# A change to a kernel

A Trainium2 kernel in raw Bass. Each change is traced through the code before it is run; then its result is given, and at the end why.

## The inputs

From the reference program:

~~~python
kernel_name = 'mk_vit_tower_d1_tok_img768_r4_bb1511'
~~~

The reference program's inputs, by name, type and shape:

~~~text
x: float32 [16, 3, 96, 96]
L0_tok_ln1_w: float32 [768]
L0_tok_ln1_b: float32 [768]
L0_tok_W: float32 [768, 192]
L0_tok_b: float32 [192]
L0_tok_ln2_w: float32 [192]
L0_tok_ln2_b: float32 [192]
L0_tok_cls: float32 [1, 192]
L0_tok_pos: float32 [37, 192]
L0_attn_gamma: float32 [192]
L0_attn_W_in: float32 [384, 192]
L0_attn_b_in: float32 [384]
L0_attn_conv_w: float32 [384, 4]
L0_attn_A: float32 [384, 16]
L0_attn_Bp: float32 [384, 16]
L0_attn_C: float32 [384, 16]
L0_attn_W_out: float32 [192, 384]
L0_attn_b_out: float32 [192]
L0_ffn_moe0_W1: float32 [192, 768]
L0_ffn_moe0_b1: float32 [768]
L0_ffn_moe0_W2: float32 [768, 192]
L0_ffn_moe0_b2: float32 [192]
L0_ffn_A1_W: float32 [5, 192, 768]
L0_ffn_A1_b: float32 [5, 768]
L0_ffn_A2_W: float32 [5, 768, 192]
L0_ffn_A2_b: float32 [5, 192]
L0_ffn_G_W: float32 [6, 192, 2]
L0_ffn_mids: int32 [64]
~~~

## The kernel

This version passes the check below. Parts that the changes do not touch are left out, as marked.

~~~python
import concourse.bass as bass
from concourse import mybir
from contextlib import ExitStack
def vit_tower_kernel(nc, x, ln1_w, ln1_b, tok_W, tok_b, ln2_w, ln2_b, cls, pos,
                     gamma, W_in, b_in, conv_w, A, Bp, C, W_out, b_out,
                     m0_W1, m0_b1, m0_W2, m0_b2, A1_W, A1_b, A2_W, A2_b, G_W, out):
    F32 = mybir.dt.float32
    ALU = mybir.AluOpType
    ACT = mybir.ActivationFunctionType
    AX = mybir.AxisListType
    MUL, ADD, SUB = ALU.mult, ALU.add, ALU.subtract
    NB, NC, IMG, _ = x.shape
    P = 16
    NH = NW = IMG // P
    BH = NB * NH
    D = tok_W.shape[1]
    DH = D // 2
    T = NH * NW + 1
    NT = NB * T
    E = W_in.shape[0]
    ET = E // 128
    NST = A.shape[1]
    DC = conv_w.shape[1]
    NCLS = 6
    CT = NCLS * NB
# ... lines 26 to 29 left out
    HB = 8
    H2 = P // HB
    KC = NC * H2
    EPS5, EPS6 = 1e-5, 1e-6
    SPLIT = 19 * NB
    PTILES = [(0, 128), (128, 128), (256, 128), (384, PT - 384)]
    HALF = [(0, 256), (256, PT - 256)]
    NLO, NHI = 3, 2
    PE_TAPS = [0, 2, 4, 7, 9, 12, 14, 17, 19, 22, 25, 28, 31, 34]
    PE_PARTS = [4, 3, 1, 1, 1, 1, 1]
    VE_TAPS = [k for k in range(T) if k not in PE_TAPS]
# ... lines 41 to 47 stand in the diff
            return ctx.enter_context(nc.sbuf_tensor(name, shape, F32))
        def within(area, offset, shape):
            n = 1
            for d in shape[1:]:
                n *= d
            v = area[0:shape[0], offset:offset + n]
            if len(shape) > 2:
                names = "abcd"[:len(shape) - 1]
                v = v.rearrange(f"p ({' '.join(names)}) -> p {' '.join(names)}",
                                **{k: d for k, d in zip(names[1:], shape[2:])})
            return v
        def sem(name):
            return ctx.enter_context(nc.semaphore(name))
# ... lines 61 to 67 stand in the diff
        hid = within(pixel_area, 0, [128, M, PT])
        hid_lo = within(pixel_area, M * PT, [CT, HID])
        hid_hi = within(pixel_area, M * PT + HID, [128, HID])
        line_area = sb("line_area", [128, NEXP * M * D])
        xr = within(line_area, 0, [BH, KC, NW, 128])
        A2_sb = within(line_area, 0, [128, NEXP, M, D])
        xT_area = sb("xT_area", [128, KC * NW * BH])
        xT = within(xT_area, 0, [128, KC, NW, BH])
        h3 = within(xT_area, 0, [128, 5, D])
        h3b = within(xT_area, 5 * D, [128, 5, D])
        x4 = within(xT_area, 10 * D, [128, 5, D])
        hid_cls = within(xT_area, 15 * D, [128, M, CT])
        diag_area = sb("diag_area", [128, NDG * ET * 128])
# ... lines 81 to 89 stand in the diff
        o = within(Wp_area, 0, [128, 4, D])
        W_area = sb("W_area", [128, KC * D])
        W_sb = within(W_area, 0, [128, H2, NC, D])
        W2_sb = within(W_area, 0, [128, M, D])
# ... lines 94 to 100 stand in the diff
        cw = sb("cw", [128, ET, DC])
        sq = sb("sq", [128, 6, ET * NST])
        Gk = sb("Gk", [128, T, ET])
        Kk = sb("Kk", [128, T, ET])
        ktmp = sb("ktmp", [128, DC, T, ET])
        ln2w_bc = sb("ln2w_bc", [BH, D])
        ln2b_bc = sb("ln2b_bc", [BH, D])
        posb = sb("posb", [BH, NW, D])
        bout_bc = sb("bout_bc", [128, D])
        m0b2_bc = sb("m0b2_bc", [128, D])
        cls_sb = sb("cls_sb", [NB, D])
        pos0_sb = sb("pos0_sb", [NB, D])
# ... lines 113 to 120 stand in the diff
        rs2 = sb("rs2", [BH, NW])
# ... lines 122 to 133 stand in the diff
        Wout_sb = sb("Wout_sb", [DH, 2, E])
        WinT = sb("WinT", [DH + 1, 2, E])
        WoutT = sb("WoutT", [128, ET, D])
        xnT = sb("xnT", [DH + 1, 2, NT])
# ... lines 138 to 157 left out
        g_p = sb("g_p", [CT, 2])
        g_m = sb("g_m", [CT, 2])
        gate = sb("gate", [CT, 2])
        oc1 = sb("oc1", [CT, D])
# ... lines 162 to 169 stand in the diff
        s_rw = sem("s_rw")
        l_rc = sem("l_rc")
        l_rp = sem("l_rp")
        s_out = sem("s_out")
        pool_step = sem("pool_step")
        ident_ready = sem("ident_ready")
        const_ready = sem("const_ready")
        posb_ready = sem("posb_ready")
# ... lines 178 to 189 stand in the diff
        rc_ready = sem("rc_ready")
        xs_ready = sem("xs_ready")
        ycls_ready = sem("ycls_ready")
        y_ready = sem("y_ready")
        h3_ready = sem("h3_ready")
        x4_ready = sem("x4_ready")
# ... lines 196 to 210 stand in the diff
        x_pix = x_sb.rearrange("p c (y n w) -> p c y n w", y=P, n=NW)
        WO_BANK = [6, 1, 5, 7]
# ... lines 213 to 234 stand in the diff
                         pos[1:T].rearrange("(n w) d -> n (w d)", w=NW).unsqueeze(0).broadcast_to(
                             [NB, NH, NW * D])).then_inc(l_pos, 16)
            for hh in range(2):
                sp.dma_start(gamma_col[:, hh:hh + 1], gamma[hh * DH:(hh + 1) * DH].unsqueeze(1)).then_inc(l_gamma, 16)
            sp.dma_start(Win_sb[:, :, :], W_in.rearrange("(e p) d -> p e d", p=128)).then_inc(l_Win, 16)
            sp.dma_start(WinT[DH:DH + 1, 0, :], b_in.unsqueeze(0)).then_inc(l_Win, 16)
            sp.dma_start(Wout_sb[:, :, :], W_out.rearrange("(h p) e -> p h e", p=DH)).then_inc(l_Wout, 16)
# ... lines 242 to 244 left out
            for a in range(NEXP):
                sp.dma_start(A1_sb[0:DH, a], A1_W[a].rearrange("(h p) f -> p h f", p=DH)).then_inc(l_A1, 16)
            sp.dma_start(A1_sb[DH:DH + 1, :, 0, :], A1_b.unsqueeze(0)).then_inc(l_A1, 16)
            sp.dma_start(A2b_row[:, :, :], A2_b.unsqueeze(0)).then_inc(l_A2b, 16)
            sp.dma_start(bout_bc[:, :], b_out.partition_broadcast(128)).then_inc(l_bc, 16)
            sp.dma_start(m0b2_bc[:, :], m0_b2.partition_broadcast(128)).then_inc(l_bc, 16)
            sp.dma_start(W1_sb[0:DH, :, :], m0_W1.rearrange("(h p) f -> p h f", p=DH)).then_inc(l_W1, 16)
            sp.dma_start(W1_sb[DH:DH + 1, 0, :], m0_b1.unsqueeze(0)).then_inc(l_W1, 16)
            sp.wait_ge(t_x, KC)
            sp.dma_start(W2_sb[:, :, :], m0_W2.rearrange("(m p) d -> p m d", p=128)).then_inc(l_W2, 16)
            for a in range(NEXP):
                sp.dma_start(A2_sb[:, a], A2_W[a].rearrange("(m p) d -> p m d", p=128)).then_inc(l_A2, 16)
            r_rows = r_dram.rearrange("(t b) d -> t b d", b=NB)
            sp.wait_ge(r_ready, 1)
            sp.dma_start(r_rows[0], r[0:NB, NW, :]).then_inc(s_rw, 16)
            for nw in range(NW):
                sp.wait_ge(r_ready, nw + 2)
                sp.dma_start(r_rows[1 + nw:T:NW].rearrange("n b d -> b n d"), r[:, nw, :]).then_inc(s_rw, 16)
            sp.wait_ge(s_rw, 16 * (NW + 1))
            sp.dma_start(r_tok[0:CT, 4, :], r_dram[0:CT]).then_inc(l_rc, 16)
            sp.dma_start(r_tok[:, 0:3, :], r_dram[CT:CT + 384].rearrange("(j p) d -> p j d", p=128)
                         ).then_inc(l_rp, 16)
            sp.dma_start(r_tok[0:PTILES[3][1], 3, :], r_dram[CT + 384:NT]).then_inc(l_rp, 16)
            o_rows = out.rearrange("b t d -> t b d")
            sp.wait_ge(oc_ready, 1)
            sp.dma_start(o_rows[0:NCLS], oc[:, :]).then_inc(s_out, 16)
            for j, (c0, n) in enumerate(PTILES):
                t0 = NCLS + c0 // NB
                sp.wait_ge(o_ready, j + 1)
                sp.dma_start(o_rows[t0:t0 + n // NB], o[0:n, j, :]).then_inc(s_out, 16)
            sp.wait_ge(s_out, 16 * 5)
        @block.gpsimd
        def _(pool):
            g = nc.gpsimd
            n_step = [0]
            def step(ins):
# ... lines 281 to 303 stand in the diff
                                     ssm[:, 2].rearrange("p e n -> p (e n)"), MUL))
            pool.wait_ge(pool_step, k)
            k = step(g.tensor_tensor(powr[:, 1, :], powr[:, 0, :], sA, MUL))
            base, cur, i = sA, 2, 0
            while cur < T:
                k = step(g.tensor_tensor(sq[:, i, :], base, base, MUL))
                pool.wait_ge(pool_step, k)
# ... lines 311 to 319 left out
            pool.wait_ge(l_pos, 16)
            pool.wait_ge(l_ln2, 32)
            g.tensor_tensor(posb[:, :, :], posb[:, :, :], ln2b_bc[:, :].unsqueeze(1).broadcast_to([BH, NW, D]),
                            ADD).then_inc(posb_ready, 1)
            for j in range(2):
# ... lines 325 to 330 stand in the diff
                    g.tensor_scalar(diag[:, i, e, :], ident[:, :], Kk[:, k, e:e + 1], 1.0, MUL, MUL
                                    ).then_inc(diag_ready, 1)
                if i == 3:
# ... lines 334 to 342 left out
            for j, (c0, n) in enumerate(PTILES):
                g.tensor_tensor(r_tok[0:n, j, :], r_tok[0:n, j, :], bout_bc[0:n, :], ADD).then_inc(rtok_ready, 1)
# ... lines 345 to 349 left out
            for j, (c0, n) in enumerate(PTILES):
                g.tensor_tensor(h3b[0:n, j, :], h3[0:n, j, :], m0b2_bc[0:n, :], ADD).then_inc(h3b_ready, 1)
        @block.scalar
        def _(act):
# ... lines 354 to 361 stand in the diff
                copy(xr[:, i].rearrange("p n (y w) -> p n y w", y=HB),
                     x_pix[:, c, hh * HB:(hh + 1) * HB].rearrange("p y n w -> p n y w")).then_inc(xr_ready, 1)
            def put_xT(i):
                b0 = 2 * (i % 2)
                act.wait_ge(t_x, i + 1)
                copy(xT[:, i].rearrange("p (g n) q -> p g (n q)", g=2), ps[:, b0:b0 + 2, 0:3 * BH]
# ... lines 368 to 437 stand in the diff
                copy(x_par[0:DH, hh, :, 0:CT // 2].rearrange("p j (i b) -> p j i b", b=NB),
                     ps[0:DH, 6, hh * CT:(hh + 1) * CT].rearrange("p (i j b) -> p j i b", j=2, b=NB)
                     ).then_inc(x4T_ready, 1)
            act.wait_ge(gmax_ready, 1)
            a_.activation(g_e[:, :], g_d[:, :], ACT.Exp).then_inc(gexp_ready, 1)
# ... lines 443 to 454 left out
            for q in range(2):
                act.wait_ge(t_thi, q + 1)
                for j in range(2):
                    copy(hid_cls[:, M2 * q:M2 * (q + 1)].rearrange("p m (i j b) -> p m i j b", j=2, b=NB)[:, :, :, j],
                         ps[:, 6 + q, 0:M2 * 128].rearrange("p (m j t) -> p m j t", m=M2, j=2)[:, :, j, 0:CT // 2]
                         .rearrange("p m (i b) -> p m i b", b=NB)).then_inc(hcls_ready, 1)
            act.wait_ge(t_dnpar, 1)
            copy(o_par[:, :], ps[:, 5, 0:D]).then_inc(opar_ready, 1)
            for j, (c0, n) in enumerate(PTILES):
                act.wait_ge(t_x4, j + 1)
                copy(x4T[0:DH, :, CT + c0:CT + c0 + n],
                     ps[0:DH, X4_BANK[j], 0:2 * n].rearrange("p (h t) -> p h t", h=2)).then_inc(x4T_ready, 1)
                if j % 2 == 0:
                    continue
                c0, n = HALF[j // 2]
                for m in range(M):
                    i = (j // 2) * M + m
                    act.wait_ge(t_up, i + 1)
                    a_.activation(hid[:, m, c0:c0 + n], ps[:, UP_BANK[i % 4], 0:n], ACT.Gelu).then_inc(hid_ready, 1)
        @block.vector
        def _(dve):
            v = nc.vector
            n_step = [0]
            def step(ins):
                n_step[0] += 1
                ins.then_inc(vec_step, 1)
                return n_step[0]
            v.memset(xnT[DH:DH + 1, 0, :], 1.0).then_inc(pads_ready, 1)
            v.memset(x4T[DH:DH + 1, 0, :], 1.0).then_inc(pads_ready, 1)
            v.memset(x_par[DH:DH + 1, 0, :, :], 1.0).then_inc(pads_ready, 1)
# ... lines 485 to 597 stand in the diff
                dst = Kk[:, :, :] if j == 0 else ktmp[:, j, j:T, :]
                k = step(v.tensor_tensor(dst, Gk[:, 0:T - j, :],
                                         cw[:, :, DC - 1 - j].unsqueeze(1).broadcast_to([128, T - j, ET]), MUL))
# ... lines 601 to 610 left out
            def tap(e, k, c0, c1, first):
                lo = max(c0, k * NB)
                dst, src = y[:, e, lo:c1], xp[:, e, lo - k * NB:c1 - k * NB]
                if first:
                    return v.tensor_scalar(dst, src, Kk[:, k, e:e + 1], None, MUL)
                dve.wait_ge(vec_step, last[e])
                return v.scalar_tensor_tensor(dst, src, Kk[:, k, e:e + 1], dst, MUL, ADD)
# ... lines 618 to 624 stand in the diff
                    else:
                        ins.then_inc(ycls_ready, 1)
            todo = list(VE_TAPS)
            def taps(n):
# ... lines 629 to 636 stand in the diff
                dve.wait_ge(*((t_woc, 1) if j == 4 else (t_wo, j + 1)))
                dve.wait_ge(rtok_ready, 1 if j == 4 else j + 2)
                v.tensor_tensor(h3[0:n, j, :], ps[0:n, bank, 0:D], r_tok[0:n, j, :], ADD).then_inc(h3_ready, 1)
                dve.wait_ge(h3_ready, 1 if j == 4 else j + 2)
                k = step(v.bn_stats(st4[0:n, j, :], h3[0:n, j, :]))
# ... lines 642 to 644 left out
                v.tensor_scalar(ve4[0:n, j:j + 1], ag4[0:n, j, 1:2], EPS5, None, ADD).then_inc(var4, 1)
# ... lines 646 to 655 left out
            dve.wait_ge(t_g, 1)
# ... lines 657 to 663 left out
            v.tensor_scalar(g_d[:, :], lg[:, :], g_mx[:, 0:1], None, SUB).then_inc(gmax_ready, 1)
            taps(VE_PARTS[3])
            dve.wait_ge(gexp_ready, 1)
# ... lines 667 to 694 left out
            for c0, n in HALF:
                for e in range(ET):
                    dve.wait_ge(t_y, e + 1)
                    dve.wait_ge(vec_step, last[e])
                    dst = y[:, e, CT + c0:CT + c0 + n]
                    v.tensor_tensor(dst, ps[:, Y_BANK[e], c0:c0 + n], dst, ADD).then_inc(y_ready, 1)
# ... lines 701 to 705 left out
            for j, (c0, n) in enumerate(PTILES):
                dve.wait_ge(t_dn, j + 1)
                dve.wait_ge(h3b_ready, j + 1)
                v.tensor_tensor(o[0:n, j, :], ps[0:n, WO_BANK[j], 0:D], h3b[0:n, j, :], ADD).then_inc(o_ready, 1)
        @block.tensor
        def _(pe):
            t = nc.tensor
            def mm(out_, lhsT, rhs, start, stop):
                return t.matmul(out_, lhsT, rhs, start=start, stop=stop, skip_group_check=True)
# ... lines 715 to 727 stand in the diff
                    pe.wait_ge(xT_ready, i - 1)
                for nw in range(NW):
                    ins = t.transpose(ps[:, 2 * (i % 2) + nw // 3, (nw % 3) * BH:(nw % 3 + 1) * BH],
                                      xr[:, i, nw, :], ident[0:BH, 0:BH])
# ... lines 732 to 750 stand in the diff
            product(1, every)
            turn(3)
            product(2, [0, 1])
            product(3, [0, 1])
            turn(4)
            product(2, [2, 3])
# ... lines 757 to 768 stand in the diff
                    ins = t.transpose(ps[0:DH, hh, e * 128:(e + 1) * 128], Win_sb[:, e, hh * DH:(hh + 1) * DH],
                                      ident[:, :])
                ins.then_inc(t_w, 1)
            pe.wait_ge(l_Wout, 16)
            for e in range(ET):
                for hh in range(2):
                    c0 = (e % 2) * D + hh * DH
                    ins = t.transpose(ps[:, 2 + e // 2, c0:c0 + DH], Wout_sb[:, hh, e * 128:(e + 1) * 128],
# ... lines 777 to 811 stand in the diff
                    i = todo.pop(0)
                    k = PE_TAPS[i]
# ... lines 814 to 820 stand in the diff
                        if i == NDG - 1:
                            ins.then_inc(t_y, 1)
            def project(cols, n, bank, done):
                for e in range(ET):
                    ins = mm(ps[0:n, bank, 0:D], y[:, e, cols:cols + n], WoutT[:, e, :], e == 0, e == ET - 1)
                ins.then_inc(done, 1)
            taps(PE_PARTS[0])
            pe.wait_ge(ycls_ready, ET)
            pe.wait_ge(wT_ready, 4)
# ... lines 830 to 835 left out
            ins.then_inc(t_x4c, 1)
            taps(PE_PARTS[2])
            pe.wait_ge(x4T_ready, 3)
# ... lines 839 to 842 left out
            ins.then_inc(t_g, 1)
# ... lines 844 to 895 left out
            for j, (c0, n) in enumerate(PTILES):
                pe.wait_ge(y_ready, ET * (1 + j // 2))
# ... lines 898 to 901 left out
            for q, (h0, hn) in enumerate(HALF):
                for j in (2 * q, 2 * q + 1):
# ... lines 904 to 910 left out
                    ins.then_inc(t_x4, 1)
                pe.wait_ge(x4T_ready, 3 + 2 * (q + 1))
# ... lines 913 to 947 left out
~~~

## The check

Each version is built for the chip and then run in the instruction-level simulator with its race detector on. The run must end, and the outputs must be finite and agree with the reference within bounds. A version can fail by a data race, a semaphore race, a deadlock, NaN or inf, wrong values, a read of memory that it has not written, or a refusal by the build. The simulator fills memory that was never written with NaN and refuses most reads of bytes that still belong to an earlier tile.

## Change 1, to the kernel above

~~~diff
--- before.py
+++ after.py
@@ -41,7 +41,7 @@
     VE_PARTS = [4, 2, 2, 6, 3]
     assert PE_TAPS[0] * NB <= CT and VE_TAPS[0] * NB <= CT
     NDG = len(PE_TAPS)
-    WARM = [8, 8]
+    WARM = [14, 6, 6, 6]
     ctx = ExitStack()
     with ctx:
         def sb(name, shape):
@@ -61,7 +61,7 @@
         ident = sb("ident", [128, 128])
         ones = sb("ones", [1, 64])
         sel01 = sb("sel01", [1, 2])
-        sel_rows = sb("sel_rows", [2, 2, 128])
+        eps5 = sb("eps5", [128, 1])
         neg_half = sb("neg_half", [128, 2])
         pixel_area = sb("pixel_area", [128, NC * P * IMG])
         x_sb = within(pixel_area, 0, [BH, NC, P * IMG])
@@ -81,9 +81,8 @@
         powr = within(diag_area, 0, [128, T, ET * NST])
         diag = within(diag_area, 0, [128, NDG, ET, 128])
         xp = sb("xp", [128, ET, NT])
-        tok_area = sb("tok_area", [128, 2 * NW * D])
-        ub = within(tok_area, 0, [BH, NW, D])
-        h = within(tok_area, NW * D, [BH, NW, D])
+        tok_area = sb("tok_area", [128, ET * NT])
+        h = within(tok_area, 0, [BH, NW, D])
         y = within(tok_area, 0, [128, ET, NT])
         Wp_area = sb("Wp_area", [128, KC * D])
         Wp = within(Wp_area, 0, [128, H2, NC, D])
@@ -94,7 +93,6 @@
         ln1_col = sb("ln1_col", [128, 2, H2, NC])
         tokb_row = sb("tokb_row", [1, D])
         fold_rows = sb("fold_rows", [2, D])
-        fold_bc = sb("fold_bc", [BH, 2, D])
         gamma_col = sb("gamma_col", [DH, 2])
         A2b_row = sb("A2b_row", [1, NEXP, D])
         ssm = sb("ssm", [128, 3, ET, NST])
@@ -113,8 +111,8 @@
         st1 = sb("st1", [BH, NW, NC, 6])
         ag1 = sb("ag1", [BH, NW, 2])
         ve1 = sb("ve1", [BH, NW])
-        rs1 = sb("rs1", [BH, NW])
-        nm1 = sb("nm1", [BH, NW])
+        ms1 = sb("ms1", [BH, NW, 2])
+        ms1T = sb("ms1T", [2, NW, BH])
         st2 = sb("st2", [BH, NW, 6])
         ag2 = sb("ag2", [BH, NW, 2])
         ve2 = sb("ve2", [BH, NW])
@@ -122,12 +120,9 @@
         h2 = sb("h2", [BH, NW + 1, D])
         st3 = sb("st3", [BH, NW + 1, 6])
         ag3 = sb("ag3", [BH, NW + 1, 2])
-        ve3 = sb("ve3", [BH, 2, NW + 1])
-        rs3 = sb("rs3", [BH, 2, NW + 1])
-        rms3 = sb("rms3", [BH, NW + 1])
-        sc3 = sb("sc3", [BH, NW + 1])
+        s3 = sb("s3", [BH, 2, NW + 1])
         one3 = sb("one3", [BH, NW + 1])
-        nm3 = sb("nm3", [BH, NW + 1])
+        mr3 = sb("mr3", [BH, NW + 1])
         xs = sb("xs", [BH, NW + 1, D])
         r = sb("r", [BH, NW + 1, D])
         Win_sb = sb("Win_sb", [128, ET, D])
@@ -162,8 +157,8 @@
         oc = sb("oc", [CT, D])
         ps = ctx.enter_context(nc.psum_tensor("ps", [128, 8, 512], F32))
         r_dram = nc.dram_tensor("r_scratch", [NT, D], F32).ap()
-        l_ln1, l_ssm, l_W, l_tokb, l_cls, l_ln2, l_pos = [sem(f"l_{n}") for n in (
-            "ln1", "ssm", "W", "tokb", "cls", "ln2", "pos")]
+        l_ln1, l_ssm, l_cw, l_W, l_tokb, l_cls, l_ln2, l_pos = [sem(f"l_{n}") for n in (
+            "ln1", "ssm", "cw", "W", "tokb", "cls", "ln2", "pos")]
         l_x = [sem(f"l_x{c}") for c in range(NC)]
         l_bc, l_Win, l_Wout, l_gamma, l_G, l_A1, l_A2, l_A2b, l_W1, l_W2 = [sem(f"l_{n}") for n in (
             "bc", "Win", "Wout", "gamma", "G", "A1", "A2", "A2b", "W1", "W2")]
@@ -178,12 +173,14 @@
         pow_ready = sem("pow_ready")
         perm_ready = sem("perm_ready")
         diag_ready = sem("diag_ready")
+        r_ready = sem("r_ready")
         rtok_ready = sem("rtok_ready")
         rs4_ready = sem("rs4_ready")
         h3b_ready = sem("h3b_ready")
         vec_step = sem("vec_step")
         pads_ready = sem("pads_ready")
         Wp_ready = sem("Wp_ready")
+        nm1_ready = sem("nm1_ready")
         K_ready = sem("K_ready")
         var0, var1, var2, var3, var4 = [sem(f"var{i}") for i in range(5)]
         h_read = sem("h_read")
@@ -196,15 +193,15 @@
         gmax_ready = sem("gmax_ready")
         oc_ready = sem("oc_ready")
         o_ready = sem("o_ready")
-        sig_ready, rows_ready, fold_ready, xr_ready, xT_ready, wT_ready = [sem(n) for n in (
-            "sig_ready", "rows_ready", "fold_ready", "xr_ready", "xT_ready", "wT_ready")]
+        sig_ready, rows_ready, ms1T_ready, xr_ready, xT_ready, wT_ready = [sem(n) for n in (
+            "sig_ready", "rows_ready", "ms1T_ready", "xr_ready", "xT_ready", "wT_ready")]
         rs0_ready, rs1_ready, rs2_ready, rs3_ready = [sem(f"rs{i}_ready") for i in range(4)]
-        r_ready, xnT_ready, xp_ready, x4T_ready, gexp_ready = [sem(n) for n in (
-            "r_ready", "xnT_ready", "xp_ready", "x4T_ready", "gexp_ready")]
+        xnT_ready, xp_ready, x4T_ready, gexp_ready = [sem(n) for n in (
+            "xnT_ready", "xp_ready", "x4T_ready", "gexp_ready")]
         hlo_ready, hhi_ready, hpar_ready, hcls_ready, opar_ready, hid_ready = [sem(n) for n in (
             "hlo_ready", "hhi_ready", "hpar_ready", "hcls_ready", "opar_ready", "hid_ready")]
-        t_rows, t_fold, t_x, t_h, t_w, t_xs, t_xp, t_y, t_woc, t_wo, t_x4c, t_x4, t_g = [sem(f"t_{n}") for n in (
-            "rows", "fold", "x", "h", "w", "xs", "xp", "y", "woc", "wo", "x4c", "x4", "g")]
+        t_rows, t_ms1, t_x, t_h, t_w, t_xs, t_xp, t_y, t_woc, t_wo, t_x4c, t_x4, t_g = [sem(f"t_{n}") for n in (
+            "rows", "ms1", "x", "h", "w", "xs", "xp", "y", "woc", "wo", "x4c", "x4", "g")]
         t_uplo, t_uphi, t_tlo, t_thi, t_dnpar, t_dncls, t_oc, t_up, t_dn = [sem(f"t_{n}") for n in (
             "uplo", "uphi", "tlo", "thi", "dnpar", "dncls", "oc", "up", "dn")]
         chunks = [(c, hh) for c in range(NC) for hh in range(H2)]
@@ -213,22 +210,30 @@
         X4_BANK = [2, 3, 4, 0]
         UP_BANK = [2, 3, 4, 0]
         Y_BANK = [2, 3, 4]
-        XP_BANK = [4, 5, 6, 7, 0, 1]
+        XP_BANK = [2, 3, 7, 4, 5, 2, 6, 3, 7]
+        XP_DONE = [NW * ET + ET - 2 * (ET - 1 - e) for e in range(ET)]
         NPAIR = NW // 2
         KH = [DH + 1, DH]
         HH = HID // 2
         M2 = M // 2
         def hbank(nw):
             return ps[0:BH, 4 + nw // 2, (nw % 2) * D:(nw % 2 + 1) * D]
+        def pair(q):
+            return [2 * q, 2 * q + 1]
+        def xn_cols(q):
+            return (0 if q == 0 else NB + 2 * q * BH), NB + 2 * (q + 1) * BH
         block = ctx.enter_context(nc.Block())
         @block.sync
         def _(sp):
+            def load_x(c):
+                sp.dma_start(x_sb[:, c, :], x[:, c].rearrange("b (n q) w -> b n (q w)", n=NH)).then_inc(l_x[c], 16)
+            load_x(0)
+            sp.dma_start(W_sb.rearrange("p h c d -> p h (c d)"),
+                         tok_W.rearrange("(h p c) d -> p h (c d)", h=H2, c=NC)).then_inc(l_W, 16)
             sp.dma_start(ln1_col[:, 0], ln1_w.rearrange("(h p c) -> p h c", h=H2, c=NC)).then_inc(l_ln1, 16)
             sp.dma_start(ln1_col[:, 1], ln1_b.rearrange("(h p c) -> p h c", h=H2, c=NC)).then_inc(l_ln1, 16)
-            sp.dma_start(W_sb.rearrange("p h c d -> p h (c d)"),
-                         tok_W.rearrange("(h p c) d -> p h (c d)", h=H2, c=NC)).then_inc(l_W, 16)
-            for c in range(NC):
-                sp.dma_start(x_sb[:, c, :], x[:, c].rearrange("b (n q) w -> b n (q w)", n=NH)).then_inc(l_x[c], 16)
+            load_x(1)
+            load_x(2)
             sp.dma_start(ln2w_bc[:, :], ln2_w.partition_broadcast(BH)).then_inc(l_ln2, 16)
             sp.dma_start(ln2b_bc[:, :], ln2_b.partition_broadcast(BH)).then_inc(l_ln2, 16)
             sp.dma_start(posb[:, :, :].rearrange("p n d -> p (n d)"),
@@ -281,23 +286,22 @@
                 n_step[0] += 1
                 ins.then_inc(pool_step, 1)
                 return n_step[0]
-            for i, v in enumerate((A, Bp, C)):
-                pool.dma_start(ssm[:, i], v.rearrange("(e p) n -> p e n", p=128)).then_inc(l_ssm, 16)
             k = step(g.memset(ident[:, :], 0.0))
             pool.wait_ge(pool_step, k)
             g.affine_select(out=ident[:, :], in_=ident[:, :], compare_op=ALU.not_equal, fill=1.0,
                             base=0, pattern=[[-1, 128]], channel_multiplier=1).then_inc(ident_ready, 1)
-            pool.dma_start(cls_sb[:, :], cls[0].partition_broadcast(NB)).then_inc(l_cls, 16)
-            pool.dma_start(pos0_sb[:, :], pos[0].partition_broadcast(NB)).then_inc(l_cls, 16)
-            pool.dma_start(tokb_row[:, :], tok_b.unsqueeze(0)).then_inc(l_tokb, 16)
-            pool.dma_start(cw[:, :, :], conv_w.rearrange("(e p) n -> p e n", p=128)).then_inc(l_ssm, 16)
             g.memset(ones[:, :], 1.0).then_inc(const_ready, 1)
             g.memset(sel01[:, 0:1], 0.0).then_inc(const_ready, 1)
             g.memset(sel01[:, 1:2], 1.0).then_inc(const_ready, 1)
             g.memset(neg_half[:, :], -0.5).then_inc(const_ready, 1)
+            g.memset(eps5[:, :], EPS5).then_inc(const_ready, 1)
+            for i, v in enumerate((A, Bp, C)):
+                pool.dma_start(ssm[:, i], v.rearrange("(e p) n -> p e n", p=128)).then_inc(l_ssm, 16)
+            pool.dma_start(tokb_row[:, :], tok_b.unsqueeze(0)).then_inc(l_tokb, 16)
+            pool.dma_start(cls_sb[:, :], cls[0].partition_broadcast(NB)).then_inc(l_cls, 16)
+            pool.dma_start(pos0_sb[:, :], pos[0].partition_broadcast(NB)).then_inc(l_cls, 16)
+            pool.dma_start(cw[:, :, :], conv_w.rearrange("(e p) n -> p e n", p=128)).then_inc(l_cw, 16)
             pool.wait_ge(ident_ready, 1)
-            g.tensor_scalar(sel_rows[:, :, :], ident[0:2, 0:2].unsqueeze(2).broadcast_to([2, 2, 128]),
-                            1.0, 1.0, MUL, MUL).then_inc(const_ready, 1)
             pool.wait_ge(sig_ready, 1)
             sA = ssm[:, 0].rearrange("p e n -> p (e n)")
             k = step(g.tensor_tensor(powr[:, 0, :], ssm[:, 1].rearrange("p e n -> p (e n)"),
@@ -325,6 +329,19 @@
                 g.tensor_scalar(perm[:, :, j, :],
                                 ident[:, 64 * j:64 * j + CT // 2].rearrange("p (i b) -> p i b", b=NB),
                                 1.0, 1.0, MUL, MUL).then_inc(perm_ready, 1)
+            def put_r(n, nws):
+                s = slice(nws[0], nws[-1] + 1)
+                step(g.tensor_scalar(one3[0:n, s], s3[0:n, 0, s], 1.0, 1.0, MUL, ADD))
+                k = step(g.tensor_tensor(mr3[0:n, s], ag3[0:n, s, 0], s3[0:n, 0, s], MUL))
+                pool.wait_ge(pool_step, k)
+                for nw in nws:
+                    g.tensor_scalar(r[0:n, nw, :], h2[0:n, nw, :], one3[0:n, nw:nw + 1], mr3[0:n, nw:nw + 1],
+                                    MUL, SUB).then_inc(r_ready, 1)
+            pool.wait_ge(rc_ready, 1)
+            put_r(NB, [NW])
+            for q in range(NPAIR):
+                pool.wait_ge(rc_ready, q + 2)
+                put_r(BH, pair(q))
             pool.wait_ge(K_ready, 1)
             for i, k in enumerate(PE_TAPS):
                 for e in range(ET):
@@ -354,8 +371,6 @@
             a_ = nc.scalar
             def copy(dst, src, **kw):
                 return a_.activation(dst, src, ACT.Identity, **kw)
-            act.wait_ge(l_ssm, 64)
-            a_.activation(ssm[:, :, :, :], ssm[:, :, :, :], ACT.Sigmoid).then_inc(sig_ready, 1)
             def line_up(i):
                 c, hh = chunks[i]
                 act.wait_ge(l_x[c], 16)
@@ -368,70 +383,75 @@
                      ).then_inc(xT_ready, 1)
             line_up(0)
             line_up(1)
+            put_xT(0)
+            line_up(2)
+            put_xT(1)
             act.wait_ge(t_rows, 1)
-            copy(fold_rows[:, :], ps[0:2, 6, 0:D]).then_inc(rows_ready, 1)
-            put_xT(0)
-            act.wait_ge(t_fold, 1)
-            copy(fold_bc[:, :, :], ps[0:BH, 7, 0:2 * D].rearrange("p (k d) -> p k d", k=2)).then_inc(fold_ready, 1)
-            for i in range(1, KC):
-                if i + 1 < KC:
-                    line_up(i + 1)
-                put_xT(i)
-                if i == KC - 2:
-                    act.wait_ge(var0, 1)
-                    a_.activation(rs3[0:NB, :, NW], ve3[0:NB, :, NW], ACT.Sqrt).then_inc(rs0_ready, 1)
+            copy(fold_rows[:, :], ps[0:2, 7, 0:D]).then_inc(rows_ready, 1)
+            line_up(3)
+            act.wait_ge(l_ssm, 48)
+            a_.activation(ssm[:, :, :, :], ssm[:, :, :, :], ACT.Sigmoid).then_inc(sig_ready, 1)
+            put_xT(2)
+            line_up(4)
+            put_xT(3)
+            line_up(5)
+            act.wait_ge(const_ready, 5)
             act.wait_ge(var1, 1)
-            a_.activation(rs1[:, :], ve1[:, :], ACT.Sqrt).then_inc(rs1_ready, 1)
+            a_.activation(ms1[:, :, 1], ag1[:, :, 1], ACT.Sqrt, bias=eps5[0:BH, :]).then_inc(rs1_ready, 1)
+            put_xT(4)
+            put_xT(5)
+            act.wait_ge(t_ms1, 1)
+            copy(ms1T[:, 0:3, :], ps[0:2, 7, D:D + 3 * BH].rearrange("p (n q) -> p n q", n=3)).then_inc(ms1T_ready, 1)
+            copy(ms1T[:, 3:6, :], ps[0:2, 0, 0:3 * BH].rearrange("p (n q) -> p n q", n=3)).then_inc(ms1T_ready, 1)
+            def roots2(q):
+                s = slice(2 * q, 2 * q + 2)
+                act.wait_ge(var2, q + 1)
+                a_.activation(rs2[:, s], ve2[:, s], ACT.Sqrt).then_inc(rs2_ready, 1)
+            def roots3(n, s, count):
+                act.wait_ge(var3, count)
+                a_.activation(s3[0:n, 0, s], ag3[0:n, s, 1], ACT.Sqrt, bias=eps5[0:n, :]).then_inc(rs3_ready, 1)
+                a_.activation(s3[0:n, 1, s], ag3[0:n, s, 1], ACT.Sqrt).then_inc(rs3_ready, 1)
+            roots3(NB, slice(NW, NW + 1), 1)
             act.wait_ge(l_gamma, 32)
             for hh in range(2):
                 act.wait_ge(t_w, hh + 1)
                 copy(WinT[0:DH, hh, :], ps[0:DH, hh, 0:E], scale=gamma_col[:, hh:hh + 1]).then_inc(wT_ready, 1)
+            def put_xnT(q):
+                act.wait_ge(t_xs, q + 2)
+                c0 = NB + 2 * q * BH
+                copy(xnT[0:DH, :, c0:c0 + 2 * BH].rearrange("p h (n q) -> p n h q", n=2),
+                     ps[0:DH, q % 2, 0:4 * BH].rearrange("p (n h q) -> p n h q", n=2, h=2)).then_inc(xnT_ready, 1)
+            def put_xp(q):
+                c0, c1 = xn_cols(q)
+                n0 = c1 - c0 - 2 * BH
+                for e in range(ET):
+                    i = q * ET + e
+                    act.wait_ge(t_xp, i + 1)
+                    if q == 0:
+                        copy(xp[:, e, 0:NB], ps[:, XP_BANK[i], 0:NB]).then_inc(xp_ready, 1)
+                    for j in range(2):
+                        copy(xp[:, e, NB:NT].rearrange("p (h n b) -> p n h b", h=NH, b=NB)[:, 2 * q + j],
+                             ps[:, XP_BANK[i], n0 + j * BH:n0 + (j + 1) * BH].rearrange("p (b h) -> p h b", h=NH)
+                             ).then_inc(xp_ready, 1)
+            roots2(0)
+            act.wait_ge(t_xs, 1)
+            copy(xnT[0:DH, :, 0:NB], ps[0:DH, 7, 0:2 * NB].rearrange("p (h b) -> p h b", h=2)
+                 ).then_inc(xnT_ready, 1)
+            roots3(BH, slice(0, 2), 2)
             act.wait_ge(t_w, 3)
             copy(WoutT[:, 0:2, :], ps[:, 2, 0:2 * D].rearrange("p (e d) -> p e d", e=2)).then_inc(wT_ready, 1)
             act.wait_ge(t_w, 4)
             copy(WoutT[:, 2, :], ps[:, 3, 0:D]).then_inc(wT_ready, 1)
-            def roots2(q):
-                s = slice(2 * q, 2 * q + 2)
-                act.wait_ge(var2, q + 1)
-                a_.activation(rs2[:, s], ve2[:, s], ACT.Sqrt).then_inc(rs2_ready, 1)
-            def roots3(q):
-                s = slice(2 * q, 2 * q + 2)
-                act.wait_ge(var3, q + 1)
-                a_.activation(rs3[:, :, s], ve3[:, :, s], ACT.Sqrt).then_inc(rs3_ready, 1)
-            def put_xnT(nw):
-                act.wait_ge(t_xs, nw + 2)
-                dst = xnT[0:DH, :, :].rearrange("p h (t b) -> p h t b", b=NB)[:, :, 1 + nw:T:NW, :]
-                src = ps[0:DH, nw % 4, 0:2 * BH].rearrange("p (h b n) -> p h n b", h=2, n=NH)
-                for hh in range(2):
-                    copy(dst[:, hh], src[:, hh]).then_inc(xnT_ready, 1)
-            def put_r(nw, n):
-                act.wait_ge(rc_ready, 1 if nw == NW else 2 + nw // 2)
-                copy(r[0:n, nw, :], h2[0:n, nw, :], bias=nm3[0:n, nw:nw + 1], scale=one3[0:n, nw:nw + 1]
-                     ).then_inc(r_ready, 1)
-            put_r(NW, NB)
-            act.wait_ge(t_xs, 1)
-            copy(xnT[0:DH, :, 0:NB], ps[0:DH, 7, 96:96 + 2 * NB].rearrange("p (h b) -> p h b", h=2)
-                 ).then_inc(xnT_ready, 1)
-            roots2(0)
-            roots3(0)
             roots2(1)
-            put_r(0, BH)
-            roots3(1)
-            for nw in (0, 1):
-                put_xnT(nw)
+            put_xnT(0)
+            roots3(BH, slice(2, 4), 3)
             roots2(2)
-            put_r(1, BH)
-            roots3(2)
-            for nw in range(2, NW):
-                put_xnT(nw)
-            for nw in (2, 3):
-                put_r(nw, BH)
-            for i in range(2 * ET):
-                e, c0, c1 = i % ET, (0, SPLIT)[i // ET], (SPLIT, NT)[i // ET]
-                act.wait_ge(t_xp, i + 1)
-                copy(xp[:, e, c0:c1], ps[:, XP_BANK[i], 0:c1 - c0]).then_inc(xp_ready, 1)
-                if i < 2:
-                    put_r(4 + i, BH)
+            put_xp(0)
+            put_xnT(1)
+            roots3(BH, slice(4, 6), 4)
+            put_xp(1)
+            put_xnT(2)
+            put_xp(2)
             act.wait_ge(t_x4c, 1)
             copy(x4T[0:DH, :, 0:CT], ps[0:DH, 6, 0:2 * CT].rearrange("p (h t) -> p h t", h=2)).then_inc(x4T_ready, 1)
             for hh in range(2):
@@ -485,113 +505,85 @@
             v.memset(x_par[0:DH, :, :, CT // 2:], 0.0).then_inc(pads_ready, 1)
             v.memset(hid_par[:, :, :, CT // 2:], 0.0).then_inc(pads_ready, 1)
             v.memset(ve4[96:128, 3:4], 1.0).then_inc(pads_ready, 1)
-            def scale_W():
-                dve.wait_ge(l_ln1, 32)
-                dve.wait_ge(l_W, 16)
-                for c, hh in chunks:
-                    v.tensor_scalar(Wp[:, hh, c, :], W_sb[:, hh, c, :], ln1_col[:, 0, hh, c:c + 1], None, MUL
-                                    ).then_inc(Wp_ready, 1)
-            def norm3_stats(rows, nws, done):
+            def norm3_stats(rows, nws):
                 for nw in nws:
                     k = step(v.bn_stats(st3[0:rows, nw, :], h2[0:rows, nw, :]))
                 dve.wait_ge(vec_step, k)
                 for nw in nws:
-                    k = step(v.bn_aggr(ag3[0:rows, nw, :], st3[0:rows, nw, :]))
+                    ins = v.bn_aggr(ag3[0:rows, nw, :], st3[0:rows, nw, :])
+                ins.then_inc(var3, 1)
+            def norm3_apply(rows, nws, count):
                 s = slice(nws[0], nws[-1] + 1)
+                dve.wait_ge(var3, count)
+                dve.wait_ge(rs3_ready, 2 * count)
+                k = step(v.scalar_tensor_tensor(s3[0:rows, 1, s], s3[0:rows, 0, s], EPS6, s3[0:rows, 1, s], MUL, ADD))
                 dve.wait_ge(vec_step, k)
-                k = step(v.tensor_scalar(ve3[0:rows, 0, s], ag3[0:rows, s, 1], EPS5, None, ADD))
-                k2 = step(v.tensor_copy(ve3[0:rows, 1, s], ag3[0:rows, s, 1]))
-                dve.wait_ge(vec_step, k2)
-                v.reciprocal(ve3[0:rows, 0, s], ve3[0:rows, 0, s]).then_inc(done, 1)
-            def norm3_apply(rows, nws):
-                s = slice(nws[0], nws[-1] + 1)
-                k = step(v.tensor_tensor(rms3[0:rows, s], rs3[0:rows, 0, s], rs3[0:rows, 1, s], MUL))
-                step(v.tensor_scalar(one3[0:rows, s], rs3[0:rows, 0, s], 1.0, None, ADD))
-                dve.wait_ge(vec_step, k)
-                k = step(v.tensor_scalar(rms3[0:rows, s], rms3[0:rows, s], EPS6, None, ADD))
-                v.scalar_tensor_tensor(nm3[0:rows, s], ag3[0:rows, s, 0], -1.0, rs3[0:rows, 0, s], MUL, MUL
-                                       ).then_inc(rc_ready, 1)
-                dve.wait_ge(vec_step, k)
-                k = step(v.reciprocal(rms3[0:rows, s], rms3[0:rows, s]))
-                dve.wait_ge(vec_step, k)
-                k = step(v.tensor_tensor(sc3[0:rows, s], rms3[0:rows, s], rs3[0:rows, 0, s], MUL))
-                dve.wait_ge(vec_step, k)
+                v.reciprocal(s3[0:rows, :, s], s3[0:rows, :, s]).then_inc(rc_ready, 1)
+                dve.wait_ge(rc_ready, count)
                 for nw in nws:
                     v.tensor_scalar(xs[0:rows, nw, :], h2[0:rows, nw, :], ag3[0:rows, nw, 0:1],
-                                    sc3[0:rows, nw:nw + 1], SUB, MUL).then_inc(xs_ready, 1)
-            scale_W()
-            dve.wait_ge(l_cls, 32)
-            k = step(v.tensor_tensor(h2[0:NB, NW, :], cls_sb[:, :], pos0_sb[:, :], ADD))
-            dve.wait_ge(vec_step, k)
-            norm3_stats(NB, [NW], var0)
+                                    s3[0:rows, 1, nw:nw + 1], SUB, MUL).then_inc(xs_ready, 1)
             for c in range(NC):
                 dve.wait_ge(l_x[c], 16)
                 for nw in range(NW):
                     k = step(v.bn_stats(st1[:, nw, c, :], x_pix[:, c, :, nw, :]))
+                if c == 0:
+                    dve.wait_ge(l_ln1, 32)
+                    dve.wait_ge(l_W, 16)
+                    for cc, hh in chunks:
+                        v.tensor_scalar(Wp[:, hh, cc, :], W_sb[:, hh, cc, :], ln1_col[:, 0, hh, cc:cc + 1], None, MUL
+                                        ).then_inc(Wp_ready, 1)
             dve.wait_ge(vec_step, k)
             for nw in range(NW):
-                k = step(v.bn_aggr(ag1[:, nw, :], st1[:, nw].rearrange("p c s -> p (c s)")))
-            dve.wait_ge(vec_step, k)
-            k = step(v.tensor_scalar(ve1[:, :], ag1[:, :, 1], EPS5, None, ADD))
-            dve.wait_ge(vec_step, k)
-            v.reciprocal(ve1[:, :], ve1[:, :]).then_inc(var1, 1)
-            dve.wait_ge(rs0_ready, 1)
-            norm3_apply(NB, [NW])
-            dve.wait_ge(rs1_ready, 1)
-            k = step(v.scalar_tensor_tensor(nm1[:, :], ag1[:, :, 0], -1.0, rs1[:, :], MUL, MUL))
-            dve.wait_ge(vec_step, k)
-            dve.wait_ge(fold_ready, 1)
-            def pair(q):
-                return [2 * q, 2 * q + 1]
+                ins = v.bn_aggr(ag1[:, nw, :], st1[:, nw].rearrange("p c s -> p (c s)"))
+            ins.then_inc(var1, 1)
+            dve.wait_ge(var1, 1)
+            v.tensor_scalar(ms1[:, :, 0], ag1[:, :, 0], -1.0, None, MUL).then_inc(nm1_ready, 1)
+            k = step(v.tensor_scalar(ve1[:, :], ag1[:, :, 1], EPS5, EPS5, ADD, MUL))
+            dve.wait_ge(l_cls, 32)
+            k = step(v.tensor_tensor(h2[0:NB, NW, :], cls_sb[:, :], pos0_sb[:, :], ADD))
+            dve.wait_ge(vec_step, k)
+            norm3_stats(NB, [NW])
             def token_rows(q):
+                dve.wait_ge(t_h, 2 * q + 2)
                 for nw in pair(q):
-                    k = step(v.scalar_tensor_tensor(ub[:, nw, :], fold_bc[:, 0, :], nm1[:, nw:nw + 1],
-                                                    fold_bc[:, 1, :], MUL, ADD))
-                dve.wait_ge(vec_step, k)
-                for nw in pair(q):
-                    dve.wait_ge(t_h, 2 * q + 2)
-                    v.scalar_tensor_tensor(h[:, nw, :], hbank(nw), rs1[:, nw:nw + 1], ub[:, nw, :], MUL, ADD
-                                           ).then_inc(h_read, 1)
-                for nw in pair(q):
-                    dve.wait_ge(h_read, nw + 1)
-                    k = step(v.bn_stats(st2[:, nw, :], h[:, nw, :]))
+                    k = step(v.bn_stats(st2[:, nw, :], hbank(nw)))
                 dve.wait_ge(vec_step, k)
                 for nw in pair(q):
                     k = step(v.bn_aggr(ag2[:, nw, :], st2[:, nw, :]))
                 s = slice(2 * q, 2 * q + 2)
                 dve.wait_ge(vec_step, k)
-                k = step(v.tensor_scalar(ve2[:, s], ag2[:, s, 1], EPS5, None, ADD))
-                dve.wait_ge(vec_step, k)
-                v.reciprocal(ve2[:, s], ve2[:, s]).then_inc(var2, 1)
+                v.tensor_tensor(ve2[:, s], ag2[:, s, 1], ve1[:, s], ADD).then_inc(var2, 1)
                 if q == 0:
                     dve.wait_ge(l_ln2, 32)
                 for nw in pair(q):
-                    k = step(v.scalar_tensor_tensor(h[:, nw, :], h[:, nw, :], ag2[:, nw, 0:1], ln2w_bc[:, :],
-                                                    SUB, MUL))
-                return k
-            def tokens(q, k):
-                dve.wait_ge(vec_step, k)
+                    v.scalar_tensor_tensor(h[:, nw, :], hbank(nw), ag2[:, nw, 0:1], ln2w_bc[:, :],
+                                           SUB, MUL).then_inc(h_read, 1)
+            def tokens(q):
+                s = slice(2 * q, 2 * q + 2)
                 dve.wait_ge(rs2_ready, q + 1)
+                k = step(v.reciprocal(rs2[:, s], rs2[:, s]))
                 if q == 0:
                     dve.wait_ge(posb_ready, 1)
+                dve.wait_ge(vec_step, k)
+                dve.wait_ge(h_read, 2 * q + 2)
                 for nw in pair(q):
                     k = step(v.scalar_tensor_tensor(h2[:, nw, :], h[:, nw, :], rs2[:, nw:nw + 1], posb[:, nw, :],
                                                     MUL, ADD))
                 dve.wait_ge(vec_step, k)
-                norm3_stats(BH, pair(q), var3)
-            def layer_rows(q):
-                dve.wait_ge(rs3_ready, q + 1)
-                norm3_apply(BH, pair(q))
-            k = token_rows(0)
-            tokens(0, k)
-            k = token_rows(1)
-            layer_rows(0)
-            tokens(1, k)
-            k = token_rows(2)
-            layer_rows(1)
-            tokens(2, k)
-            layer_rows(2)
+                norm3_stats(BH, pair(q))
+            token_rows(0)
+            norm3_apply(NB, [NW], 1)
+            tokens(0)
+            token_rows(1)
+            norm3_apply(BH, pair(0), 2)
+            tokens(1)
+            token_rows(2)
+            norm3_apply(BH, pair(1), 3)
+            tokens(2)
+            norm3_apply(BH, pair(2), 4)
             dve.wait_ge(pow_ready, 1)
+            dve.wait_ge(l_cw, 16)
             k = step(v.tensor_reduce(Gk[:, :, :], powr.rearrange("p k (e n) -> p k e n", e=ET), AX.X, ADD))
             dve.wait_ge(vec_step, k)
             for j in range(DC):
@@ -618,7 +610,7 @@
             for k in range(NCLS):
                 for e in range(ET):
                     if k == 0:
-                        dve.wait_ge(xp_ready, e + 1)
+                        dve.wait_ge(xp_ready, XP_DONE[e])
                     ins = tap(e, k, 0, CT, k == 0)
                     if k < NCLS - 1:
                         last[e] = step(ins)
@@ -629,8 +621,6 @@
                 for _ in range(min(n, len(todo))):
                     k = todo.pop(0)
                     for e in range(ET):
-                        if k == VE_TAPS[0]:
-                            dve.wait_ge(xp_ready, ET + e + 1)
                         last[e] = step(tap(e, k, CT, NT, k == VE_TAPS[0]))
             dve.wait_ge(pads_ready, 6)
             def norm4(j, n, bank):
@@ -715,13 +705,8 @@
             def keep_warm(n, bank):
                 for _ in range(n):
                     mm(ps[:, bank, 0:128], ident[:, :], ident[:, :], True, True)
-            pe.wait_ge(l_ln1, 32)
-            pe.wait_ge(l_W, 16)
-            for i, (c, hh) in enumerate(chunks):
-                mm(ps[0:2, 6, 0:D], ln1_col[:, :, hh, c], W_sb[:, hh, c, :], i == 0, False)
-            pe.wait_ge(const_ready, 5)
-            pe.wait_ge(l_tokb, 16)
-            mm(ps[0:2, 6, 0:D], sel01[:, :], tokb_row[:, :], False, True).then_inc(t_rows, 1)
+            pe.wait_ge(ident_ready, 1)
+            keep_warm(WARM[0], 7)
             def turn(i):
                 pe.wait_ge(xr_ready, i + 1)
                 if i >= 2:
@@ -732,19 +717,22 @@
                 ins.then_inc(t_x, 1)
             def product(i, nws):
                 c, hh = chunks[i]
+                pe.wait_ge(Wp_ready, i + 1)
                 pe.wait_ge(xT_ready, i + 1)
                 for nw in nws:
-                    ins = mm(hbank(nw), xT[:, i, nw, :], Wp[:, hh, c, :], i == 0 and nw % 2 == 0, i == KC - 1)
-                    if i == KC - 1:
-                        ins.then_inc(t_h, 1)
-            pe.wait_ge(ident_ready, 1)
+                    mm(hbank(nw), xT[:, i, nw, :], Wp[:, hh, c, :], i == 0 and nw % 2 == 0, False)
+            def fold(nws):
+                for nw in nws:
+                    mm(hbank(nw), ms1T[:, nw, :], fold_rows[:, :], False, True).then_inc(t_h, 1)
             turn(0)
-            pe.wait_ge(rows_ready, 1)
-            for i in range(2):
-                ins = mm(ps[0:BH, 7, i * D:(i + 1) * D], sel_rows[:, i, 0:BH], fold_rows[:, :], i == 0, True)
-            ins.then_inc(t_fold, 1)
             turn(1)
-            pe.wait_ge(Wp_ready, KC)
+            pe.wait_ge(l_ln1, 32)
+            pe.wait_ge(l_W, 16)
+            for i, (c, hh) in enumerate(chunks):
+                mm(ps[0:2, 7, 0:D], ln1_col[:, :, hh, c], W_sb[:, hh, c, :], i == 0, False)
+            pe.wait_ge(const_ready, 5)
+            pe.wait_ge(l_tokb, 16)
+            mm(ps[0:2, 7, 0:D], sel01[:, :], tokb_row[:, :], False, True).then_inc(t_rows, 1)
             every = list(range(NW))
             product(0, every)
             turn(2)
@@ -757,12 +745,22 @@
             product(3, [2, 3])
             turn(5)
             product(4, [0, 1])
+            pe.wait_ge(rows_ready, 1)
+            pe.wait_ge(nm1_ready, 1)
+            pe.wait_ge(rs1_ready, 1)
+            for nw in range(NW):
+                out_ = ps[0:2, 7, D + nw * BH:D + (nw + 1) * BH] if nw < 3 else ps[0:2, 0, (nw - 3) * BH:(nw - 2) * BH]
+                ins = t.transpose(out_, ms1[:, nw, :], ident[0:BH, 0:BH])
+            ins.then_inc(t_ms1, 1)
             product(5, [0, 1])
             product(4, [2, 3])
+            pe.wait_ge(ms1T_ready, 2)
+            fold([0, 1])
             product(5, [2, 3])
+            fold([2, 3])
             for i in range(2, KC):
                 product(i, [4, 5])
-            pe.wait_ge(xT_ready, KC)
+            fold([4, 5])
             pe.wait_ge(l_Win, 32)
             for hh in range(2):
                 for e in range(ET):
@@ -777,35 +775,32 @@
                                       ident[0:DH, 0:DH])
                 if e >= 1:
                     ins.then_inc(t_w, 1)
-            pe.wait_ge(fold_ready, 1)
             pe.wait_ge(xs_ready, 1)
             for hh in range(2):
-                ins = t.transpose(ps[0:DH, 7, 96 + hh * NB:96 + (hh + 1) * NB], xs[0:NB, NW, hh * DH:(hh + 1) * DH],
+                ins = t.transpose(ps[0:DH, 7, hh * NB:(hh + 1) * NB], xs[0:NB, NW, hh * DH:(hh + 1) * DH],
                                   ident[0:NB, 0:NB])
             ins.then_inc(t_xs, 1)
-            pe.wait_ge(h_read, 4)
-            keep_warm(WARM[0], 5)
-            for nw in range(NW):
-                if nw == 2:
-                    keep_warm(WARM[1], 5)
-                pe.wait_ge(xs_ready, nw + 2)
-                if nw < 4:
-                    pe.wait_ge(wT_ready, (1, 2, 3, 4)[nw])
-                else:
-                    pe.wait_ge(xnT_ready, 1 + 2 * (nw - 3))
-                for hh in range(2):
-                    ins = t.transpose(ps[0:DH, nw % 4, hh * BH:(hh + 1) * BH], xs[:, nw, hh * DH:(hh + 1) * DH],
-                                      ident[0:BH, 0:BH])
+            pe.wait_ge(wT_ready, 4)
+            pe.wait_ge(pads_ready, 6)
+            for q in range(NPAIR):
+                keep_warm(WARM[1 + q], 7)
+                pe.wait_ge(xs_ready, 2 * q + 3)
+                for nw in pair(q):
+                    for hh in range(2):
+                        c0 = (2 * (nw % 2) + hh) * BH
+                        ins = t.transpose(ps[0:DH, q % 2, c0:c0 + BH], xs[:, nw, hh * DH:(hh + 1) * DH],
+                                          ident[0:BH, 0:BH])
                 ins.then_inc(t_xs, 1)
-            pe.wait_ge(pads_ready, 6)
-            pe.wait_ge(h_read, NW)
-            pe.wait_ge(xnT_ready, 1 + 2 * NW)
-            for i in range(2 * ET):
-                e, c0, c1 = i % ET, (0, SPLIT)[i // ET], (SPLIT, NT)[i // ET]
-                for hh in range(2):
-                    ins = mm(ps[:, XP_BANK[i], 0:c1 - c0], WinT[0:KH[hh], hh, e * 128:(e + 1) * 128],
-                             xnT[0:KH[hh], hh, c0:c1], hh == 0, hh == 1)
-                ins.then_inc(t_xp, 1)
+                pe.wait_ge(xnT_ready, q + 2)
+                c0, c1 = xn_cols(q)
+                for e in range(ET):
+                    i = q * ET + e
+                    if i >= 5:
+                        pe.wait_ge(xp_ready, {5: 3, 7: 6, 8: 9}.get(i, 3))
+                    for hh in range(2):
+                        ins = mm(ps[:, XP_BANK[i], 0:c1 - c0], WinT[0:KH[hh], hh, e * 128:(e + 1) * 128],
+                                 xnT[0:KH[hh], hh, c0:c1], hh == 0, hh == 1)
+                    ins.then_inc(t_xp, 1)
             todo = list(range(NDG))
             def taps(n):
                 for _ in range(min(n, len(todo))):
@@ -814,7 +809,7 @@
                     lo = max(CT, k * NB)
                     for e in range(ET):
                         if i == 0:
-                            pe.wait_ge(xp_ready, ET + e + 1)
+                            pe.wait_ge(xp_ready, XP_DONE[e])
                         pe.wait_ge(diag_ready, i * ET + e + 1)
                         ins = mm(ps[:, Y_BANK[e], lo - CT:PT], diag[:, i, e, :], xp[:, e, lo - k * NB:NT - k * NB],
                                  i == 0, i == NDG - 1)
~~~

### Trace

1. Hunks in diff order.
 - `WARM` grows from two entries to four.
 - `eps5` replaces `sel_rows`; `tok_area` becomes `ET * NT` wide and `ub` goes; `fold_bc` goes.
 - `rs1`/`nm1` become `ms1` and `ms1T`; `ve3`, `rs3`, `rms3`, `sc3`, `nm3` become `s3` and `mr3`.
 - Semaphores: `l_cw`, `nm1_ready`, `ms1T_ready`, `t_ms1` are new; the fold pair goes; `r_ready` is now Pool's.
 - `XP_BANK` becomes nine banks, and `XP_DONE`, `pair`, `xn_cols` are added.
 - Sync reorders its loads. Pool reorders its DMAs and gains `put_r`.
 - Scalar has a new order: `ms1`, `roots3`, pairwise `put_xnT`, and `put_xp` with two or three increments per `e`.
 - Vector reads `hbank` directly, sets `ve1` to eps times (var plus eps), and has new norm-3 arithmetic.
 - Tensor warms on bank 7, moves the row sums to bank 7, adds `fold` into `hbank`, and runs three rounds of xs transposes and xp products.

2. Sizes. `nw // 3` with two banks and three pairs give NW = NH = 6, T = 37. `PT = 31*NB` must lie between 385 and 512. NB = 16 fits with `xnT` and `ident[0:BH, 0:BH]`: BH = 96, CT = 96, NT = 592, PT = 496. The constants fit D = 192, DH = 96, ET = 3, KC = 6. `tok_area` is 1776 floats where 2304 stood; `h` takes 1152 of them and `y` exactly 1776. The new buffers are smaller than those removed.

3. Does folding the mean into PSUM keep the values? `fold` adds `ms1T` (rows −mean and std) times `fold_rows` (rows w·W and b·W + tok_b), giving std times the true token row. Its LayerNorm needs variance plus EPS5·std², which is `v.tensor_scalar(ve1[:, :], ag1[:, :, 1], EPS5, EPS5, ADD, MUL)` added in `ve2`. The square root on ScalarE and the reciprocal on VectorE then scale it. The norm-3 form 1/(sd + EPS6·S), with S = sqrt(var + EPS5), equals the old rstd/(rstd·sd + EPS6). `r` is h2·(1 + rstd) − mean·rstd, as `put_r` computes it. The arithmetic holds.

4. Are `ms1` and `eps5` written before use? ScalarE waits `const_ready` 5 and `var1` 1; Pool's memsets give five increments, `eps5` last. PE waits `rows_ready`, `nm1_ready` and `rs1_ready` before transposing both columns. The outputs take bank 7 columns 192 to 480 and bank 0 columns 0 to 288. Bank 0 was last read by `put_xT(4)`, and `product(4, [0, 1])` already waited `xT_ready` 5. `pe.wait_ge(ms1T_ready, 2)` then stands before the first `fold` and before the Win transposes reuse bank 0. The removed `xT_ready` KC wait is covered by `product(5, ...)`, which waits for 6.

5. Can the opening order lock up? `turn(5)` needs `xr_ready` 6 and `xT_ready` 4; ScalarE issues `line_up(5)` and `put_xT(3)` before it waits `var1`. `var1` depends only on loads and VectorE work. Then `put_xT(4)`, `put_xT(5)` and the `t_ms1` copies follow in the order that PE needs. VectorE waits `t_h` 2, 4, 6, which `fold` raises in that order. In the middle, `roots2(1)` precedes `put_xnT(0)`, so `tokens(1)` gets its root. Pool's `put_r` comes after `posb_ready`, so `tokens(0)` does not wait behind it. No cycle appears.

6. Layout and counts for xp. `xn_cols` gives 0–208, 208–400, 400–592. `put_xnT` stores (nw, b, h) columns, and `put_xp` reads `(b h) -> p h b` into `(h n b)` at pair member 2q+j, with n0 = 16, 0, 0. Increments run 9 for q = 0, 15 after q = 1, 21 after q = 2. `XP_DONE` is 17, 19, 21, exactly the last increment for each `e`.

7. Product banks. The outputs go to 2, 3, 7 for q = 0; 4, 5, 2 for q = 1; 6, 3, 7 for q = 2. Banks 4, 5 and 6 were read by `token_rows`; `xs_ready` 5 comes from `norm3_apply(BH, pair(1), 3)`, issued after `token_rows(2)`, so the lost `h_read` waits are replaced. Bank 2 at i = 5 waits `xp_ready` 3, bank 3 at i = 7 waits 6, bank 7 at i = 8 waits 9. Among the products themselves, every reuse is guarded.

8. Who else writes bank 7? `keep_warm(WARM[1 + q], 7)` writes `ps[:, 7, 0:128]` at the top of every round. For q = 0 the earlier reader is the class-row copy of `ps[0:DH, 7, 0:2 * NB]`. ScalarE issues it before the `WoutT` copies, and PE waits `wT_ready` 4 first, so round 0 is ordered.

9. For q = 1: round 0 ends with i = 2, which writes `ps[:, XP_BANK[2], 0:208]`, bank 7, and increments `t_xp` to 3. PE's very next instructions are `keep_warm(6, 7)`, six start=True matmuls over columns 0 to 128 of that bank. The next wait, `pe.wait_ge(xs_ready, 5)`, stands after them. Could an earlier wait cover ScalarE's read? The last one was `xnT_ready` 2, raised by `put_xnT(0)`. ScalarE's `put_xp(0)` comes later, behind `roots3(BH, slice(2, 4), 3)` and `roots2(2)`, and reads bank 7 for e = 2 only after e = 0 and 1. No semaphore makes PE wait for that read: the `xp_ready` 9 guard stands only at i = 8 of round 2.

10. So the warm-up overwrites columns that `put_xp(0)` has yet to copy. The Trainium skill's PSUM page says that two engines on one bank and quadrant must be semaphore-guarded, since the hardware does not arbitrate. Round 2 repeats it: before its `keep_warm(6, 7)` PE has waited only `xp_ready` 3, while the bank 7 read completes at 9.

11. Weighing. The unordered pair, PE warm-up writes against ScalarE reads of bank 7, exists on every schedule and is met in the xp phase. Clobbered `xp` columns would also give wrong finite values at the end, but the race detector should report the pair before the outputs are compared. The build, the waits and the arithmetic traced above raise nothing earlier. The forecast is a data race on PSUM bank 7.

Verdict before the run: it fails with a data race (chance of passing: 3 in 100).

### Result

The version failed with a data race.

~~~text
RaceCondition: Single-core race (core 0)
WRITE(W_area) without proper synchronization with prior op READ(W_area) which is DVE instruction #17, but this WRITE is only synchronized with DVE instructions through #16. The current op is SDMA packets on HWDGE queue of SP (qSPDynamicHW) engines 0,1,2,3,4,5,6,7,8,9,10,11,12,13,14,15 (#27 on engine 0).
Prior Instruction I-421 : DVE TensorScalarPtr out=[dt.float32@Wp_area_set+384:[[1152, 128], [1, 192]]] in=[dt.float32@W_area_set+384:[[1152, 128], [1, 192]], dt.float32@ln1_col_set+2:[[12, 128], [1, 1]]] op0=AluOpType.mult reverse0=False op1=AluOpType.bypass reverse1=False apply_transpose=False is_tensor_scalar_addr=False is_scalar_tensor_tensor=False is_tensor_tensor_scan=False negate_second_output=False  update:S[Wp_ready]++1
Current Instruction I-80 :  SP DMACopy wait:S[t_x]>=6 out=[dt.float32@W_area_set:[[1152, 128], [192, 6], [1, 192]]] in=[dt.float32@in_L0_ffn_moe0_W2_dram_set:[[192, 128], [24576, 6], [1, 192]]] queue=qSPDynamicHW mode=Copy oob_is_err=True cce_op=AluOpType.bypass single_packet=False ant_dge_precooked=True  update:S[l_W2]+=16
~~~

## Trying a fix

The message names SP's load of `W2_sb` into `W_area`, waiting only `t_x` 6, against DVE instruction #17. That instruction reads `W_area` at +384, which is `W_sb[:, 0, 2, :]`, chunk 4 in `chunks`, and raises `Wp_ready` to 5. Formerly PE waited `Wp_ready` KC before `product(0, every)`, so `turn(5)` and `t_x` 6 followed all six reads. The change made `product` wait `i + 1`; the last product before `turn(5)` is chunk 3, so `t_x` 6 proves only `Wp_ready` 4, DVE #16. A repair must make the load follow all scalings. A wait by SP does so and keeps PE's early start. PE's own row-sum reads already precede `turn(2)`. A second missing order is that of steps 8 to 10: rounds 1 and 2 warm up in bank 7 before ScalarE's `xp` read is covered. Warming in the bank that the round's transposes overwrite supplies it.

~~~diff
--- before.py
+++ after.py
@@ -257,4 +257,5 @@
             sp.dma_start(W1_sb[DH:DH + 1, 0, :], m0_b1.unsqueeze(0)).then_inc(l_W1, 16)
             sp.wait_ge(t_x, KC)
+            sp.wait_ge(Wp_ready, KC)
             sp.dma_start(W2_sb[:, :, :], m0_W2.rearrange("(m p) d -> p m d", p=128)).then_inc(l_W2, 16)
             for a in range(NEXP):
@@ -784,5 +785,5 @@
             pe.wait_ge(pads_ready, 6)
             for q in range(NPAIR):
-                keep_warm(WARM[1 + q], 7)
+                keep_warm(WARM[1 + q], q % 2)
                 pe.wait_ge(xs_ready, 2 * q + 3)
                 for nw in pair(q):
~~~

`Wp_ready` 6 orders both of the remaining `W_sb` reads before the load, and VectorE raises it without needing any later load, so no cycle forms. Warm-up banks are 0, 1, 0: `wT_ready` 4 covers the first two, and `xnT_ready` 2, already waited in round 0, covers the third. The same round's transposes rewrite every column copied. The counts for `xp`, `xs_ready` and `r_ready` agree on recount. The remaining risk is a fault in omitted lines or a numerical one. Chance of passing: 85 in 100.

The patched version passed the check.

The run confirms that the two edits together pass; the patched version was not run on a chip. It cures the fault: the load now follows all six scalings. The new wait also holds back SP's `A2_sb` loads, which stand behind it and do not need the scalings.

The try's "rounds 1 and 2" is false. Round 2's warm-up in bank 7 was ordered through `xnT_ready` 3. The bank edit was not tested alone, so its need rests on the code of round 1 and not on a run.

## Why change 1 failed

The rule comes from the Trainium skill's overview and DMA page: engines run independently, and a wait before a DMA is made by the queue that issues it. A load that reuses memory which other engines read is safe against those reads when the waits that its queue has made before it together imply every one of them.

The protection before the change was indirect, through PE's full-count wait. `xr_ready` and `xT_ready` cannot replace it: ScalarE issues `line_up(5)` and `put_xT(3)` before its `var1` wait. A chip could therefore load W2 bytes into the scaling too (not run).

The trace in hindsight. The forecast of a data race was right, but by a wrong cause. Step 9 decided it, on bank 7; the reported pair is on `W_area`, and no step asked what `t_x` 6 still implied once the `Wp_ready` KC wait went.

Step 9's pair holds by the code for round 1, but no run reported it. In the patched version `keep_warm(WARM[1 + q], q % 2)` leaves bank 7.

Step 10 is false on round 2: "PE has waited only `xp_ready` 3". In round 1 PE also waited `xnT_ready` 3, raised by `put_xnT(1)`, which ScalarE runs after `put_xp(0)`, so round 2 was ordered.

Step 11 is false where it says that the waits "raise nothing earlier": the W2 load was reported first.

To carry over. When a wait for a full count is split into per-step waits, list every other queue that relied on it through a later semaphore, here SP's reuse of `W_area` behind `t_x`, and recount what that semaphore still implies.
